# A change to a kernel

A Trainium2 kernel in raw Bass. Each change is traced through the code before it is run; then its result is given, and at the end why.

## The inputs

From the reference program:

~~~python
kernel_name = 'mk_prb_d1_jaxref_r8_7c9216'
~~~

The reference program's inputs, by name, type and shape:

~~~text
L0_attn_x: float32 [1, 2048, 256]
L0_attn_Wqkv: float32 [768, 256]
L0_attn_Wout: float32 [256, 256]
L0_ffn_gate_w: float32 [32, 256]
L0_ffn_w11: float32 [32, 128, 256]
L0_ffn_w33: float32 [32, 128, 256]
L0_ffn_w22: float32 [32, 256, 128]
L0_ffn_sw1: float32 [256, 256]
L0_ffn_sw2: float32 [256, 256]
L0_ffn_sw3: float32 [256, 256]
~~~

## The kernel

This version passes the check below. Parts that the changes do not touch are left out, as marked.

~~~python
from contextlib import ExitStack
import numpy as np
import concourse.bass as bass
from concourse import mybir
ALU = mybir.AluOpType
ACT = mybir.ActivationFunctionType
AX = mybir.AxisListType
F32 = mybir.dt.float32
BF16 = mybir.dt.bfloat16
I32 = mybir.dt.int32
U32 = mybir.dt.uint32
F16 = mybir.dt.float16
P = 128
T = 2048
NT = T // P
D = 256
DC = D // P
H = 16
DH = D // H
HG = 4
NG = H // HG
GW = HG * DH
E = 32
INTER = 128
# ... lines 25 to 27 left out
TOPK = 6
ROUTE_SCALE = 2.5
EPS = 1e-5
SLOT_TILES = T * TOPK // P + E
SLOTS = SLOT_TILES * P
ATTN_SCALE = DH ** -0.5
TERMS = 6
KQ = TERMS * DH
KM = KQ + 3
CH = 512
NCH = T // CH
TPC = CH // P
# ... lines 40 to 49 stand in the diff
GONE = -1e30
SENTINEL = 1e38
PICKED = 2e38
C_QK, C_V, C_G, C_U, C_L = 0, 2 * D, 3 * D, 4 * D, 5 * D
C_END = C_L + E
EARLY, LATE = slice(0, QT4), slice(QT4, NT)
HALF = NT // 2
def strips(g, c):
# ... lines 58 to 77 stand in the diff
        if t + 1 in tiles:
            order.append(("oT", t + 1))
        order.append(("oM", t))
    return order
# ... lines 82 to 87 left out
def whole_order():
    key_blocks = [(g, c, kb) for g in range(NG) for c in range(NCH) for kb in range(TPC * (c + 1))]
    scores, score_goals = [], [(0, 0)]
# ... lines 91 to 94 left out
    for g in range(1, NG):
        for c in range(NCH):
            scores += turns(g, c)
            scores += strips(g, c)
            if c == 1 and g + 1 < NG:
                scores.append(("prep", g + 1, 0))
# ... lines 101 to 115 stand in the diff
        nonlocal at
        at += 1
        for fill in fills:
            steps, goals, done = fill
            upto = len(steps) if everything else max(done, due(goals, at))
            for step in steps[done:upto]:
                order.append(step)
                if step[0] == "mx" and step == strips(step[1], step[2])[-1]:
                    order.append(("mc", *step[1:3]))
                    later.append((at + 2, ("mt", *step[1:3])))
            fill[2] = upto
# ... lines 127 to 145 stand in the diff
        some()
        pending = (g, c, kb)
# ... lines 148 to 168 stand in the diff
    MC_AT = places(order, lambda step: step[0] == "mc")
    with ExitStack() as ctx:
        def sb(name, shape, dt=F32):
            return ctx.enter_context(nc.sbuf_tensor(name, shape, dt))
        def sem(name):
            return ctx.enter_context(nc.semaphore(name))
        d_ring = [ctx.enter_context(nc.psum_tensor(f"vector_banks{i}", [P, 2, 512], F32)) for i in range(2)]
        bank = [d_ring[0][:, 0, :], d_ring[0][:, 1, :], d_ring[1][:, 0, :], d_ring[1][:, 1, :]]
        bank += [ctx.enter_context(nc.psum_tensor(f"bank{i}", [P, 512], F32)) for i in range(4, 8)]
        a_ring = bank[4:6]
        pv_bank, gu_bank = bank[6], bank[7]
        def carve(region, words):
            at = 0
            def take(shape, dt=F32):
                nonlocal at
                n = int(np.prod(shape[1:])) * (2 if dt in (BF16, F16) else 4) // 4
                part = region[0:shape[0], at:at + n]
                at += n
                assert at <= words
                if dt != F32:
                    part = part.bitcast(dt)
                if len(shape) == 3:
                    part = part.rearrange("p (a b) -> p a b", b=shape[2])
                elif len(shape) == 4:
                    part = part.rearrange("p (a b c) -> p a b c", b=shape[2], c=shape[3])
                return part
            return take
        turned = sb("turned", [P, 2 * HG * T])
        probs = sb("probs", [P, 4 * 2 * CH])
        QW = HG * T // 2
        before = carve(turned[:, 0:2 * QW], 2 * QW)
# ... lines 200 to 205 stand in the diff
        v_all = sb("v_all", [P, NT, D])
        o_all = v_all
        ident = sb("ident", [P, P])
        identb = sb("identb", [P, P], BF16)
# ... lines 210 to 220 left out
        xT = [before([P, DC, P]) for b in range(2)]
# ... lines 222 to 228 left out
        hT = [before([P, DC, P]) for b in range(2)]
        logit = routing([P, NT, E])
        sig = routing([P, NT, E])
        key = routing([P, NT, E])
        gx = routing([P, NT, G + TOPK_G])
        ex = routing([P, NT, E + 8 - TOPK])
# ... lines 235 to 249 stand in the diff
        ones_e = routing([P, E])
        cnt = routing([P, E], I32)
        pad = routing([P, E])
        ends = sb("ends", [P, E])
        tile_at = sb("tile_at", [P, 1])
        tile_i = sb("tile_i", [P, 1], I32)
        owner = sb("owner", [P, 1])
        owner_cmp = routing([P, E])
        owner_row = sb("owner_row", [1, P], I32)
# ... lines 259 to 265 stand in the diff
        def q_turned(rows, j, q0, w):
            return QK[rows, j * T + q0:j * T + q0 + w]
        def k_turned(par, rows, j, k0, w):
            at = (1 + par) * HG * T + j * T + k0
# ... lines 270 to 277 left out
        mneg = sb("mneg", [P, TPC * HG])
        mrem = sb("mrem", [P, TPC * HG])
        mcat = sb("mcat", [P, TPC * HG, 3], BF16)
        oT = sb("oT", [P, CH])
# ... lines 282 to 307 stand in the diff
            def load_x(tiles):
                sp.dma_start(res[:, tiles, :], x[tiles.start * P:tiles.stop * P, :].rearrange("(t p) d -> p t d", p=P)
                             ).then_inc(s["x_in"], 16)
            load_x(EARLY)
            for dst, src, width in ((C_QK, wqkvT, 3 * D), (C_G, sw1T, D), (C_U, sw3T, D), (C_L, gateT, E)):
                sp.dma_start(wcat[:, :, dst:dst + width],
                             src.rearrange("(c p) n -> p c n", p=P)).then_inc(s["w_in"], 16)
            sp.dma_start(cos_sb[:, :, :], cos.rearrange("(t p) n -> p t n", p=P)).then_inc(s["tables_in"], 16)
            sp.dma_start(sin_sb[:, :, :], sin.rearrange("(t p) n -> p t n", p=P)).then_inc(s["tables_in"], 16)
            sp.wait_ge(s["x_in"], 16)
            load_x(LATE)
            sp.dma_start(sw2[:, :, :], sw2T.rearrange("(c p) n -> p c n", p=P)).then_inc(s["w2_in"], 16)
# ... lines 320 to 344 stand in the diff
            for t in range(NT):
                sp.wait_ge(s["vector_bank_read"], D_AT["oM", t] + 1)
                sp.dma_start(out[t * P:(t + 1) * P, :], res[:, t, :]).then_inc(s["written"], 16)
# ... lines 348 to 354 stand in the diff
            gp.memset(mask_q[:, :], 0.0)
            gp.memset(mask_k[:, :], 0.0)
            gp.memset(triu[:, :], 1.0)
            gp.memset(onesb[:, :], 1.0)
            gp.memset(ones_e[:, :], 1.0)
            gp.memset(cat[1][:, :, :, KQ:KM], 1.0)
# ... lines 361 to 370 stand in the diff
                                 pattern=[[-1, P]], channel_multiplier=1)
            gp.affine_select(out=mask_q[:, :], in_=mask_q[:, :], compare_op=ALU.is_ge, fill=MASKED, base=0,
                             pattern=[[-1, P]], channel_multiplier=1)
            gp.affine_select(out=mask_k[:, :], in_=mask_k[:, :], compare_op=ALU.is_ge, fill=MASKED, base=0,
# ... lines 375 to 377 left out
            gp.tensor_copy(tile_at[:, :], tile_i[:, :]).then_inc(s["ident_made"], 1)
            places = (((0, 1, 4), (2, 3), 5), ((0, 2, 5), (1, 3), 4))
            def prepare(g, tiles, signal=True):
                left = rem[:, 0:tiles.stop - tiles.start, :, :]
                for c, (his, mids, lo) in zip(range(2), places):
# ... lines 383 to 393 left out
                    last = gp.tensor_tensor(part(lo), left, part(mids[0]), ALU.subtract)
                    gp.drain()
                if signal:
                    last.then_inc(s["parts_ready"], 1)
            for quarter in range(4):
                gp.wait_ge(s["qk_ready"], QT4 * (quarter + 1))
                prepare(0, slice(QT4 * quarter, QT4 * (quarter + 1)), quarter % 2 == 1)
            def prepare_next(g, half):
                for ring, full in ((A_AT, "scalar_bank_full"), (D_AT, "vector_bank_full")):
                    read = [ring[step] for c in (2 * half, 2 * half + 1) for step in turns(g - 1, c) if step in ring]
                    if read:
# ... lines 405 to 443 stand in the diff
            def copy(dst, src):
                return A(dst, src, ACT.Copy)
            def row_turned(t, b, early=False):
                act.wait_ge(s["xT_psum"], t + 1)
                if not early:
                    act.wait_ge(s["proj_done"], t - 1)
                copy(xT[b][:, :, :], bank[0][:, 0:D].rearrange("p (c n) -> p c n", n=P)).then_inc(s["xT_ready"], 1)
            def proj_read(t, b, early=False):
# ... lines 452 to 458 left out
                copy(logit[:, bass.ds(t, 1), :].rearrange("p a n -> p (a n)"), bank[5][:, D:D + E]).then_inc(s["proj_read"], 1)
# ... lines 460 to 464 left out
            def gate_exp(quarter):
                act.drain()
                A(sig[:, bass.ds(QT4 * quarter, QT4), :], logit[:, bass.ds(QT4 * quarter, QT4), :], ACT.Exp,
                  scale=-1.0).then_inc(s["sig_exp"], 1)
# ... lines 469 to 497 left out
            def attend(steps, pvs, score_steps):
                for step in steps:
                    n = A_AT.get(step)
                    if step[0] in ("q", "k") and n is not None:
                        kind, g, j, c = step
                        at, rows = (0, KQ) if kind == "q" else ((1 + parity(g)) * HG * T, KM)
# ... lines 504 to 509 left out
                    elif step[0] == "oe":
                        _, g, c = step
                        act.wait_ge(s["pv_done"], pvs)
                        before_it = [x for x in OE_AT if OE_AT[x] == OE_AT[step] - 1]
                        if before_it:
                            act.wait_ge(s["vector_bank_full"], D_AT["ot", before_it[0][1], before_it[0][2]] + 1)
                        copy(oT[:, :], pv_bank[:, :]).then_inc(s["o_read"], 1)
                    elif step[0] == "st":
                        _, g, c, kb, h = step
# ... lines 519 to 521 left out
                        act.wait_ge(s["scalar_bank_full"], n + 1)
                        if pvs >= 2:
                            act.wait_ge(s["pv_done"], pvs - (h >= 2))
                        A(PT[v // 2 % 4][:, v % 2, 0:width], a_ring[n % 2][:, 0:width], ACT.Exp).then_inc(s["scalar_bank_read"], 1)
# ... lines 526 to 556 stand in the diff
            def norm(t):
                row = res[:, bass.ds(t, 1), :].rearrange("p a n -> p (a n)")
                V.tensor_scalar(xn_all[:, t, :], row, mv[:, bass.ds(t, 1), 0], rstd[:, bass.ds(t, 1)],
                                ALU.subtract, ALU.mult).then_inc(s["xn_ready"], 1)
            def rope(t, b):
# ... lines 562 to 565 left out
                for c in range(2):
# ... lines 567 to 569 left out
                    for odd in range(2):
                        last = V.tensor_tensor(
# ... lines 572 to 610 left out
            def route(quarter):
# ... lines 612 to 638 left out
                V.tensor_scalar(pickb[:, tiles, :], ex[:, tiles, 0:E], PICKED, None, ALU.is_equal).then_inc(s["pick_ready"], 1)
# ... lines 640 to 643 left out
                V.tensor_reduce(wsum[:, tiles], wgt[:, tiles, :], AX.X, ALU.add)
                dve.drain()
                V.reciprocal(wsum[:, tiles], wsum[:, tiles])
# ... lines 647 to 667 stand in the diff
            shared_add(NT - 1)
            dve.drain()
            dve.wait_ge(s["ranks_done"], 1)
# ... lines 671 to 686 left out
            V.tensor_scalar(owner[:, :], owner[:, :], float(E - 1), None, ALU.min).then_inc(s["owner_ready"], 1)
            V.tensor_tensor(key[:, :, :], key[:, :, :], pick[:, :, :], ALU.mult)
            dve.drain()
# ... lines 690 to 719 stand in the diff
                    ring = d_ring[n % 2] if n is not None else None
                    if step[0] == "mx":
                        _, g, c, t, j, p = step
                        w = CH if p < c else (t % TPC + 1) * P
                        dve.wait_ge(s["vector_bank_full"], n + 1)
                        V.tensor_reduce(mpart[:, t % TPC, 2 * j:2 * j + 2, p], ring[:, :, 0:w], AX.X,
                                        ALU.max).then_inc(s["vector_bank_read"], 1)
                    elif step[0] == "k" and n is not None:
                        _, g, j, c = step
                        dve.wait_ge(s["vector_bank_full"], n + 1)
                        V.tensor_copy(two_heads((1 + parity(g)) * HG * T, slice(0, KM), j, c),
                                      ring[0:KM, 0, :].bitcast(BF16).rearrange("p (h q) -> p h q", q=CH)
                                      ).then_inc(s["vector_bank_read"], 1)
# ... lines 733 to 751 left out
                    elif step[0] == "oT":
                        t = step[1]
                        dve.wait_ge(s["vector_bank_full"], n + 1)
                        V.tensor_copy(otT[t % 2][:, :, :], ring[:, 0, 0:D].rearrange("p (c n) -> p c n", n=P)
                                      ).then_inc(s["vector_bank_read"], 1)
                    elif step[0] == "oM":
                        t = step[1]
                        dve.wait_ge(s["vector_bank_full"], n + 1)
                        dve.wait_ge(combined[t % TPC], 16 * TOPK * (t // TPC + 1))
                        V.tensor_tensor(res[:, t, :], res[:, t, :], ring[:, 0, 0:D], ALU.add).then_inc(s["vector_bank_read"], 1)
                    elif step[0] == "ot":
                        _, g, c = step
                        dve.wait_ge(s["vector_bank_full"], n + 1)
                        o4 = ring[:, 0, :].rearrange("p (t h v) -> p t h v", t=TPC, h=HG)
                        V.reciprocal(rden[:, :, :], o4[:, :, :, DH])
                        dve.drain()
# ... lines 768 to 794 stand in the diff
            def turn(dst, src, eye):
                return nc.tensor.transpose(dst, src, eye)
            def turn_row(t, first=False):
# ... lines 798 to 800 left out
                for c in range(DC):
                    last = turn(bank[0][:, c * P:(c + 1) * P], xn_all[:, t, c * P:(c + 1) * P], ident[:, :])
                last.then_inc(s["xT_psum"], 1)
            def proj(t, b, first=False, early=False):
# ... lines 805 to 808 left out
                for dst, c0, c1 in ((bank[1 + b], C_QK, C_V), (bank[3 + b], C_V, C_U), (bank[5], C_U, C_END)):
                    if c0 == C_U and not first:
                        pe.wait_ge(s["proj_read"], t)
                    for c in range(DC):
                        last = mm(dst[:, 0:c1 - c0], xT[b][:, c, :], wcat[:, c, c0:c1], start=c == 0, stop=c == DC - 1)
                last.then_inc(s["proj_done"], 1)
            def turn_hidden(t, b, first=False):
# ... lines 816 to 818 left out
                for c in range(DC):
                    last = turn(bank[7][:, c * P:(c + 1) * P], hb[b][:, c * P:(c + 1) * P], ident[:, :])
                last.then_inc(s["hT_psum"], 1)
            def shared_down(t, b, first=False):
# ... lines 823 to 825 left out
                for c in range(DC):
                    last = mm(bank[6][:, 0:D], hT[b][:, c, :], sw2[:, c, :], start=c == 0, stop=c == DC - 1)
# ... lines 828 to 855 left out
            def weights(k):
                if k not in expert_of:
                    expert_of[k] = pe.value_load(owner_row[0:1, k:k + 1])
                return expert_of[k]
            def attend(steps):
                for step in steps:
# ... lines 862 to 905 left out
                    elif step[0] == "st":
# ... lines 907 to 913 left out
                        if diag:
                            last = mm(ring[:, 0:P], identb[:, :], mask_k[:, :], start=False, stop=True)
                        last.then_inc(full, 1)
                    elif step[0] == "pv":
                        _, g, c, kb = step
# ... lines 919 to 925 left out
                        for h in range(HG):
                            last = mm(pv_bank[VW * h:VW * (h + 1), off:CH], V4[:, kb, h, :],
# ... lines 928 to 930 left out
                    elif step[0] == "ot":
                        _, g, c = step
                        pe.wait_ge(s["o_read"], OE_AT["oe", g, c] + 1)
                        for t in range(TPC):
                            last = turn(ring[:, 0, t * P:(t + 1) * P], oT[:, t * P:(t + 1) * P], ident[:, :])
                        last.then_inc(full, 1)
                    elif step[0] == "oT":
                        t = step[1]
                        pe.wait_ge(s["vector_bank_read"], D_AT["ot", NG - 1, t // TPC] + 1)
                        for c in range(DC):
                            last = turn(ring[:, 0, c * P:(c + 1) * P], o_all[:, t, c * P:(c + 1) * P], ident[:, :])
                        last.then_inc(full, 1)
                    elif step[0] == "oM":
                        t = step[1]
                        pe.wait_ge(s["vector_bank_read"], D_AT["oT", t] + 1)
# ... lines 946 to 980 stand in the diff
            for d in range(1, NT):
                mm(bank[2][:, d * E:], onesb[:, :], pk[:, 0:(NT - d) * E], start=False, stop=True, skip_group_check=True)
            for t in range(NT):
                last = mm(bank[3][:, 0:E], onesb[:, :], pickb[:, t, :], start=t == 0, stop=t == NT - 1)
            last.then_inc(s["ranks_done"], 1)
            pe.wait_ge(s["shared_added"], NT)
            attend(opening)
            pe.wait_ge(s["owner_ready"], 1)
# ... lines 989 to 995 stand in the diff
    ang = np.concatenate([ang, ang], axis=1).astype(np.float64)
    sign = np.where(np.arange(DH) % 2 == 0, -1.0, 1.0)
    c, n = np.cos(ang), np.sin(ang) * sign
# ... lines 999 to 1027 left out
~~~

## The check

Each version is built for the chip and then run in the instruction-level simulator with its race detector on. The run must end, and the outputs must be finite and agree with the reference within bounds. A version can fail by a data race, a semaphore race, a deadlock, NaN or inf, wrong values, a read of memory that it has not written, or a refusal by the build. The simulator fills memory that was never written with NaN and refuses most reads of bytes that still belong to an earlier tile. The race detector takes semaphore waits and drains, with what follows from them, as order. Queue order serves between TensorE's matmuls and transposes, except in the row-tile case below; on another engine it does not order a compute instruction's write after an earlier compute instruction's read, whatever the distance. It also counts as data races, when nothing orders them, two engines on one PSUM bank and 32-partition quadrant, reads included; two matmuls from different row tiles of one tiling mode into one bank and quadrant; and two Pool instructions in which different Q7 cores both read or both write the same 16 partitions, the cores being counted from each operand's start partition. A wait on an engine's compute instruction covers its earlier compute instructions. Most reads of SBUF or PSUM bytes last written under another tensor's name are refused, padding included.

## Change 1, to the kernel above

~~~diff
--- before.py
+++ after.py
@@ -40,10 +40,13 @@
 QT4 = NT // 4
 NB = 4
 FT = 4
-XR = 4
-BLOCKS = NG * TPC * NCH * (NCH + 1) // 2
-MOE_FROM, MOE_TO = 27, 122
-PROJECT_FROM = 150
+XR = 8
+HOT = 4
+XW = D + E
+AHEAD = 4
+TOKENS_FROM, TOKENS_TO = 4, 21
+EXPERTS_AT = (1, NCH - 1)
+PROJECT_FROM = 146
 VW = 32
 MASKED = -1e30
 SATURATED = 16.6355
@@ -58,20 +61,6 @@
     return [("mx", g, c, t, j, p) for t in range(TPC * c, TPC * c + TPC) for j in range(HG // 2) for p in range(c + 1)]
 def turns(g, c):
     return [(kind, g, j, c) for kind in ("q", "k") for j in range(HG // 2)]
-def experts():
-    order = []
-    for k in range(SLOT_TILES + 1):
-        if k < SLOT_TILES:
-            order.append(("xT", k))
-        if k:
-            order.append(("hT", k - 1))
-        if k < SLOT_TILES:
-            order.append(("gu", k))
-        if k:
-            order.append(("dn", k - 1))
-        if k < SLOT_TILES:
-            order.append(("gd", k))
-    return order
 def projections(tiles):
     order = [("oT", tiles[0])]
     for t in tiles:
@@ -101,15 +90,15 @@
         if g + 1 < NG:
             scores.append(("prep", g + 1, 1))
         score_goals.append((4 * (key_blocks.index((g, NCH - 1, 0)) - 1), len(scores)))
-    moe = experts()
-    moe_goals = [(0, 0), (4 * MOE_FROM, 0), (4 * MOE_TO, len(moe))]
+    tokens = [("tok", t) for t in range(NT)] + [("tokens",)]
+    token_goals = [(0, 0), (4 * TOKENS_FROM, 0), (4 * TOKENS_TO, len(tokens))]
     ready = NT - TPC
     ends = projections(range(ready))
     end_goals = [(0, 0), (4 * PROJECT_FROM, 0), (4 * (len(key_blocks) - 1), len(ends))]
     order = [step for c in range(NCH) for step in turns(0, c)]
     opening = len(order)
     order += strips(0, 0) + [("mc", 0, 0), ("mt", 0, 0)]
-    fills = [[scores, score_goals, 0], [moe, moe_goals, 0], [ends, end_goals, 0]]
+    fills = [[scores, score_goals, 0], [tokens, token_goals, 0], [ends, end_goals, 0]]
     later = []
     at = 0
     def some(everything=False):
@@ -127,19 +116,26 @@
         for when, step in [x for x in later if x[0] <= at]:
             order.append(step)
             later.remove((when, step))
+    def values(pending):
+        order.append(("pv", *pending))
+        if pending[2] == TPC * (pending[1] + 1) - 1:
+            order.append(("oe", *pending[:2]))
+            later.append((at + 4, ("ot", *pending[:2])))
+            if pending[1] == NCH - 1:
+                order.append(("v4", pending[0] + 1))
     pending = None
     for g, c, kb in key_blocks:
+        if (g, c, kb) == (*EXPERTS_AT, 0):
+            values(pending)
+            order.append(later.pop()[1])
+            pending = None
+            before = len(order)
         order.append(("st", g, c, kb, 0))
         some()
         order.append(("st", g, c, kb, 1))
         some()
         if pending:
-            order.append(("pv", *pending))
-            if pending[2] == TPC * (pending[1] + 1) - 1:
-                order.append(("oe", *pending[:2]))
-                later.append((at + 4, ("ot", *pending[:2])))
-                if pending[1] == NCH - 1:
-                    order.append(("v4", pending[0] + 1))
+            values(pending)
         order.append(("st", g, c, kb, 2))
         some()
         order.append(("st", g, c, kb, 3))
@@ -148,21 +144,20 @@
     some(True)
     assert not later
     order += [("pv", *pending), ("oe", *pending[:2]), ("ot", *pending[:2])]
-    return order[:opening], order[opening:] + projections(range(ready, NT))
+    return order[:opening], order[opening:before], order[before:] + projections(range(ready, NT))
 def places(order, belongs):
     return {step: n for n, step in enumerate(step for step in order if belongs(step))}
 def for_scalar(step):
-    return step[0] in ("st", "q", "hT", "dn") or step[0] == "k" and step[1] == 0
+    return step[0] in ("st", "q") or step[0] == "k" and step[1] == 0
 def for_vector(step):
-    return step[0] in ("mx", "mt", "ot", "oT", "oM", "xT") or step[0] == "k" and step[1] > 0
+    return step[0] in ("mx", "mt", "ot", "oT", "oM") or step[0] == "k" and step[1] > 0
 def parity(group):
     return group % 2
 def layer(nc, x, wqkvT, sw1T, sw3T, gateT, sw2T, woutT, wexp, cos, sin, out):
-    xn_dram = nc.dram_tensor("normed_rows", [T, D], F32, kind="Internal").ap()
-    tok_dram = nc.dram_tensor("slot_tokens", [SLOTS, 2], F32, kind="Internal").ap()
+    xn_dram = nc.dram_tensor("normed_rows", [T, XW], F32, kind="Internal").ap()
     yg_dram = nc.dram_tensor("expert_rows", [SLOTS, D], F32, kind="Internal").ap()
-    opening, attention = whole_order()
-    order = opening + attention
+    opening, early, late = whole_order()
+    order = opening + early + late
     A_AT, D_AT = places(order, for_scalar), places(order, for_vector)
     PV_AT = places(order, lambda step: step[0] == "pv")
     OE_AT = places(order, lambda step: step[0] == "oe")
@@ -200,6 +195,7 @@
         routing = carve(turned[:, 2 * QW:], 2 * QW)
         ffn = carve(turned[:, 3 * QW:], QW)
         before_probs = carve(probs, 4 * 2 * CH)
+        ffn_probs = carve(probs, 4 * 2 * CH)
         res = sb("res", [P, NT, D])
         xn_all = sb("xn_all", [P, NT, D])
         qk_all = sb("qk_all", [P, NT, 2 * D])
@@ -235,15 +231,17 @@
         top = routing([P, NT, 8])
         pick = routing([P, NT, E])
         pickb = routing([P, NT, E], BF16)
-        zeros = routing([P, SLOT_TILES * 2])
+        lo_hot = [routing([P, TOPK, P], F16) for b in range(HOT)]
+        hi_hot = [routing([P, TOPK, P], F16) for b in range(HOT)]
+        row_i = routing([P, P], I32)
+        count_from_0 = routing([P, P], F16)
+        count_from_1 = routing([P, P], F16)
+        token_i = routing([P, NT], I32)
+        token = routing([P, NT])
         hi_i = routing([P, NT, TOPK], U32)
         hi = routing([P, NT, TOPK])
-        token_i = routing([P, NT], U32)
-        pairs = sb("pairs", [P, NT, TOPK, 2])
-        place = routing([P, NT, TOPK])
-        place_i = sb("place_i", [P, NT, TOPK], U32)
+        lo1 = routing([P, NT, TOPK])
         wgt = routing([P, NT, E])
-        wsel = routing([P, NT, E])
         wsum = sb("wsum", [P, NT])
         triu = sb("triu", [P, P], BF16)
         onesb = sb("onesb", [P, P], BF16)
@@ -259,7 +257,8 @@
         ends_row = sb("ends_row", [1, E], I32)
         slot = sb("slot", [P, NT, 8])
         slot_i = sb("slot_i", [P, NT, TOPK], U32)
-        slot_rows = sb("slot_rows", [P, SLOT_TILES, 2])
+        tok_i = sb("tok_i", [P, SLOT_TILES], U32)
+        slot_w = sb("slot_w", [P, SLOT_TILES])
         cat = [sb("cat_q", [P, NT, HG, KQ], BF16), sb("cat_k", [P, NT, HG, KM], BF16)]
         rem = sb("rem", [P, HALF, HG, DH])
         QK = turned[:, :].bitcast(BF16)
@@ -282,26 +281,26 @@
         rden = sb("rden", [P, TPC, HG])
         wt = xn_all[:, 0:NB * 3, :].rearrange("p (b a) d -> p b (a d)", b=NB)
         wt_flat = xn_all[:, 0:NB * 3, :].rearrange("p a d -> p (a d)")
-        xg = xn_all[:, NB * 3:NB * 3 + XR, :]
-        xgT = [ffn([P, DC, P]) for b in range(2)]
-        eth = [ffn([P, INTER]) for b in range(2)]
-        em = [ffn([P, INTER]) for b in range(2)]
-        eh = [ffn([P, INTER]) for b in range(2)]
-        ehT = [ffn([P, P]) for b in range(2)]
-        ysb = [ffn([P, FT, D]) for b in range(2)]
-        otT = [xgT[b] for b in range(2)]
-        names = """x_in w_in tables_in w2_in xn_stored ident_made zeros_made zeroed
+        xg = ffn([P, XR, XW])
+        otT = [ffn([P, DC, P]) for b in range(2)]
+        xgT = [ffn_probs([P, DC, P]) for b in range(2)]
+        eth = [ffn_probs([P, INTER]) for b in range(2)]
+        em = [ffn_probs([P, INTER]) for b in range(2)]
+        eh = [ffn_probs([P, INTER]) for b in range(2)]
+        ehT = [ffn_probs([P, P]) for b in range(2)]
+        ysb = [ffn_probs([P, FT, D]) for b in range(2)]
+        names = """x_in w_in tables_in w2_in xn_stored ident_made counts_made
             var_ready root_ready xn_ready qk_ready xT_psum xT_ready proj_done rope_done proj_read act_ready hT_psum hT_ready
             shared_done shared_added
             sig_exp pick_ready ranks_done owner_ready owner_psum owner_row_ready plan_ready slots_ready
-            token_pairs_made pairs_ready scattered slot_rows_in
+            routed weights_stored hot_made hot_used tok_ready slot_w_made
             parts_ready vector_bank_full vector_bank_read scalar_bank_full scalar_bank_read
             v4_ready mcat_ready pv_done o_read
-            gu_done gate_ready exp_h_ready weights_in written""".split()
+            exp_x_psum exp_x_ready gu_done gate_ready exp_h_ready exp_hT_psum exp_hT_ready y_done y_read weights_in written""".split()
         s = {n: sem(n) for n in names}
         rows_in = [sem(f"rows_in{b}") for b in range(XR)]
         y_stored = [sem(f"y_stored{b}") for b in range(2)]
-        combined = [sem(f"combined{b}") for b in range(TPC)]
+        combined = [sem(f"combined{b}") for b in range(AHEAD)]
         block = ctx.enter_context(nc.Block())
         @block.sync
         def _(sp):
@@ -320,25 +319,23 @@
             sp.dma_start(wout[:, :, :], woutT.rearrange("(c p) n -> p c n", p=P)).then_inc(s["w2_in"], 16)
             for quarter in range(4):
                 sp.wait_ge(s["xn_ready"], QT4 * (quarter + 1))
-                sp.dma_start(xn_dram[quarter * QT4 * P:(quarter + 1) * QT4 * P, :].rearrange("(t p) d -> p t d", p=P),
-                             xn_all[:, quarter * QT4:(quarter + 1) * QT4, :]).then_inc(s["xn_stored"], 16)
-            sp.wait_ge(s["zeros_made"], 1)
-            sp.dma_start(tok_dram.rearrange("(p n) a -> p (n a)", p=P), zeros[:, :]).then_inc(s["zeroed"], 16)
+                rows = xn_dram[quarter * QT4 * P:(quarter + 1) * QT4 * P, :].rearrange("(t p) d -> p t d", p=P)
+                sp.dma_start(rows[:, :, 0:D], xn_all[:, quarter * QT4:(quarter + 1) * QT4, :]).then_inc(s["xn_stored"], 16)
+                sp.wait_ge(s["routed"], quarter + 1)
+                sp.dma_start(rows[:, :, D:XW], wgt[:, quarter * QT4:(quarter + 1) * QT4, :]).then_inc(s["weights_stored"], 16)
             def load(e, b, first=False):
                 if not first:
-                    end = sp.value_load(ends_row[0:1, bass.ds(e - NB, 1)], min_val=1, max_val=SLOT_TILES + 2)
+                    end = sp.value_load(ends_row[0:1, bass.ds(e - NB, 1)], min_val=1, max_val=SLOT_TILES + 1)
                 if not first or b:
                     sp.wait_ge(s["weights_in"], 16 * e)
                 if not first:
-                    sp.wait_ge(s["gu_done"], end)
+                    sp.wait_ge(s["y_done"], end)
                     e = sp.snap(e, min_val=0, max_val=E - 1)
                 sp.dma_start(wt[:, b, :], wexp[bass.ds(e, 1), :, :].rearrange("e p n -> (e p) n")).then_inc(s["weights_in"], 16)
             sp.wait_ge(s["plan_ready"], 1)
             sp.wait_ge(s["xn_stored"], 16 * 4)
             for b in range(NB):
                 load(b, b, True)
-            sp.wait_ge(s["scattered"], 16 * NT * TOPK)
-            sp.dma_start(slot_rows[:, :, :], tok_dram.rearrange("(p n) a -> p n a", p=P)).then_inc(s["slot_rows_in"], 16)
             with sp.Fori(1, E // NB) as i:
                 for b in range(NB):
                     load(NB * i + b, b)
@@ -348,7 +345,6 @@
             sp.wait_ge(s["written"], 16 * NT)
         @block.gpsimd
         def _(gp):
-            gp.memset(zeros[:, :], 0.0).then_inc(s["zeros_made"], 1)
             gp.memset(V4[:, :, :, :], 0.0)
             gp.memset(ident[:, :], 0.0)
             gp.memset(identb[:, :], 0.0)
@@ -361,10 +357,14 @@
             gp.memset(gx[:, :, G:], SENTINEL)
             gp.memset(ex[:, :, E:], SENTINEL)
             gp.iota(tile_i[:, :], [[0, 1]], base=0, channel_multiplier=P)
+            gp.iota(row_i[:, :], [[1, P]], base=0, channel_multiplier=0)
             gp.iota(token_i[:, :], [[P, NT]], base=0, channel_multiplier=1)
             gp.drain()
-            gp.tensor_copy(pairs[:, :, :, :].bitcast(U32)[:, :, :, 0], token_i[:, :].unsqueeze(2).to_broadcast([P, NT, TOPK])
-                           ).then_inc(s["token_pairs_made"], 1)
+            gp.tensor_copy(count_from_0[:, :], row_i[:, :])
+            gp.tensor_copy(token[:, :], token_i[:, :])
+            gp.drain()
+            gp.tensor_scalar(count_from_1[:, :], count_from_0[:, :], 1.0, None, ALU.add)
+            gp.drain()
             gp.memset(V4[:, :, :, DH:DH + 1], 1.0)
             for m in (ident, identb):
                 gp.affine_select(out=m[:, :], in_=m[:, :], compare_op=ALU.not_equal, fill=1.0, base=0,
@@ -405,39 +405,53 @@
                         gp.wait_ge(s[full], max(read) + 1)
                 prepare(g, slice(HALF * half, HALF * (half + 1)))
             prepare_next(1, 0)
-            gp.wait_ge(s["pairs_ready"], 1)
-            gp.wait_ge(s["token_pairs_made"], 1)
-            gp.wait_ge(s["zeroed"], 16)
+            gp.wait_ge(s["slots_ready"], 1)
             for t in range(NT):
+                if t >= HOT:
+                    gp.wait_ge(s["hot_used"], t - HOT + 1)
                 for j in range(TOPK):
-                    gp.indirect_dma_start(tok_dram, bass.IndirectOffsetOnAxis(ap=place_i[:, t, j:j + 1], axis=0),
-                                          pairs[:, t, j, :], None).then_inc(s["scattered"], 16)
+                    gp.tensor_scalar(lo_hot[t % HOT][:, j, :], count_from_1[:, :], lo1[:, t, j:j + 1], None, ALU.is_equal)
+                    last = gp.tensor_scalar(hi_hot[t % HOT][:, j, :], count_from_0[:, :], hi[:, t, j:j + 1],
+                                            token[:, t:t + 1], ALU.is_equal, ALU.mult)
+                last.then_inc(s["hot_made"], 1)
             prepare_next(1, 1)
-            def gather(n):
+            prepare_next(2, 0)
+            prepare_next(2, 1)
+            gp.wait_ge(s["xn_stored"], 16 * 4)
+            gp.wait_ge(s["weights_stored"], 16 * 4)
+            gp.wait_ge(s["tok_ready"], 1)
+            gp.wait_ge(s["plan_ready"], 1)
+            def take_weights(n):
+                e = gp.value_load(owner_row[0:1, n:n + 1], min_val=0, max_val=E - 1)
+                gp.wait_ge(rows_in[n % XR], 16 * (n // XR + 1))
+                gp.tensor_copy(slot_w[:, n:n + 1], xg[:, n % XR, bass.ds(D + e, 1)]).then_inc(s["slot_w_made"], 1)
+            for n in range(SLOT_TILES):
+                if n >= XR:
+                    gp.wait_ge(s["exp_x_psum"], n - XR + 1)
+                    gp.wait_ge(s["slot_w_made"], n - XR + 1)
                 gp.indirect_dma_start(xg[:, n % XR, :], None, xn_dram,
-                                      bass.IndirectOffsetOnAxis(ap=slot_rows[:, n, 0:1].bitcast(U32), axis=0)
-                                      ).then_inc(rows_in[n % XR], 16)
-            gp.wait_ge(s["xn_stored"], 16 * 4)
-            gp.wait_ge(s["slot_rows_in"], 16)
-            for n in range(XR):
-                gather(n)
-            for step in attention:
-                if step[0] == "prep":
-                    prepare_next(*step[1:])
-                elif step[0] == "xT" and step[1] + XR < SLOT_TILES:
-                    gp.wait_ge(s["vector_bank_full"], D_AT[step] + 1)
-                    gather(step[1] + XR)
+                                      bass.IndirectOffsetOnAxis(ap=tok_i[:, n:n + 1], axis=0)).then_inc(rows_in[n % XR], 16)
+                if n >= 3:
+                    take_weights(n - 3)
+            for n in range(SLOT_TILES - 3, SLOT_TILES):
+                take_weights(n)
             for h in range(2):
                 gp.wait_ge(y_stored[h], 16 * (SLOT_TILES // (2 * FT)))
             gp.wait_ge(s["shared_added"], NT)
-            for t0 in range(0, NT, TPC):
+            def combine(tiles):
                 for j in range(TOPK):
-                    for t in range(t0, t0 + TPC):
-                        if t0 or j:
-                            gp.wait_ge(combined[t % TPC], 16 * (TOPK * (t // TPC) + j))
+                    for t in tiles:
+                        if t >= AHEAD or j:
+                            gp.wait_ge(combined[t % AHEAD], 16 * (TOPK * (t // AHEAD) + j))
                         gp.indirect_dma_start(res[:, t, :], None, yg_dram,
                                               bass.IndirectOffsetOnAxis(ap=slot_i[:, t, j:j + 1], axis=0),
-                                              compute_op=ALU.add).then_inc(combined[t % TPC], 16)
+                                              compute_op=ALU.add).then_inc(combined[t % AHEAD], 16)
+            combine(range(0, 4))
+            combine(range(4, 8))
+            prepare_next(3, 0)
+            combine(range(8, 12))
+            prepare_next(3, 1)
+            combine(range(12, 16))
         @block.scalar
         def _(act):
             A = nc.scalar.activation
@@ -526,31 +540,40 @@
                     elif step[0] == "v4":
                         act.wait_ge(s["pv_done"], pvs)
                         take_v(step[1])
-                    elif step[0] == "gu":
-                        k = step[1]
-                        act.wait_ge(s["gu_done"], k + 1)
-                        if k >= 2:
-                            act.wait_ge(s["exp_h_ready"], k - 1)
-                        g0 = k % 2 * 2 * INTER
-                        A(eth[k % 2][:, :], gu_bank[:, g0:g0 + INTER], ACT.Tanh, scale=0.5).then_inc(s["gate_ready"], 1)
-                    elif step[0] == "hT":
-                        k = step[1]
-                        act.wait_ge(s["scalar_bank_full"], n + 1)
-                        copy(ehT[k % 2][:, :], a_ring[n % 2][:, 0:P]).then_inc(s["scalar_bank_read"], 1)
-                    elif step[0] == "dn":
-                        k = step[1]
-                        h = k // FT % 2
-                        act.wait_ge(s["scalar_bank_full"], n + 1)
-                        if k % FT == 0 and k >= 2 * FT:
-                            act.wait_ge(y_stored[h], 16 * (k // (2 * FT)))
-                        copy(ysb[h][:, k % FT, :], a_ring[n % 2][:, 0:D]).then_inc(s["scalar_bank_read"], 1)
-                        if k % FT == FT - 1:
-                            act.wait_ge(s["scalar_bank_read"], n + 1)
-                            act.dma_start(yg_dram[(k - FT + 1) * P:(k + 1) * P, :].rearrange("(a p) d -> p a d", p=P),
-                                          ysb[h][:, :, :]).then_inc(y_stored[h], 16)
+                return pvs, score_steps
             attend(opening, 0, 0)
             take_v(0)
-            attend(attention, 0, 0)
+            pvs, score_steps = attend(early, 0, 0)
+            def gate(n):
+                act.wait_ge(s["gu_done"], n + 1)
+                if n >= 2:
+                    act.wait_ge(s["exp_h_ready"], n - 1)
+                A(eth[n % 2][:, :], bank[2 + n % 2][:, 0:INTER], ACT.Tanh, scale=0.5).then_inc(s["gate_ready"], 1)
+            def turn(n):
+                act.wait_ge(s["exp_hT_psum"], n + 1)
+                if n >= 2:
+                    act.wait_ge(s["y_done"], n)
+                copy(ehT[n % 2][:, :], bank[4 + n % 2][:, 0:P]).then_inc(s["exp_hT_ready"], 1)
+            def keep_y(n):
+                h = n // FT % 2
+                act.wait_ge(s["y_done"], n + 2)
+                if n % FT == 0 and n >= 2 * FT:
+                    act.wait_ge(y_stored[h], 16 * (n // (2 * FT)))
+                copy(ysb[h][:, n % FT, :], bank[6 + n % 2][:, 0:D]).then_inc(s["y_read"], 1)
+                if n % FT == FT - 1:
+                    act.wait_ge(s["y_read"], n + 1)
+                    act.dma_start(yg_dram[(n - FT + 1) * P:(n + 1) * P, :].rearrange("(a p) d -> p a d", p=P),
+                                  ysb[h][:, :, :]).then_inc(y_stored[h], 16)
+            for n in range(SLOT_TILES + 3):
+                if 1 <= n <= SLOT_TILES:
+                    gate(n - 1)
+                if 2 <= n <= SLOT_TILES + 1:
+                    turn(n - 2)
+                if n >= 3:
+                    keep_y(n - 3)
+            for h in range(2):
+                act.wait_ge(y_stored[h], 16 * (SLOT_TILES // (2 * FT)))
+            attend(late, pvs, score_steps)
         @block.vector
         def _(dve):
             V = nc.vector
@@ -647,21 +670,23 @@
                 dve.drain()
                 V.scalar_tensor_tensor(out=wgt[:, tiles, :], in0=wgt[:, tiles, :], scalar=0.5 * ROUTE_SCALE,
                                        in1=wsum[:, tiles].unsqueeze(2).to_broadcast([P, QT4, E]),
-                                       op0=ALU.mult, op1=ALU.mult)
+                                       op0=ALU.mult, op1=ALU.mult).then_inc(s["routed"], 1)
             statistics(EARLY, 1)
             dve.wait_ge(s["ident_made"], 1)
-            norm(0)
-            norm(1)
+            for t in range(4):
+                norm(t)
             dve.wait_ge(s["tables_in"], 16 * 2)
             for t in range(NT):
-                if t + 2 < NT:
-                    norm(t + 2)
+                if 2 <= t < NT - 4:
+                    norm(t + 4)
                 rope(t, t % 2)
                 shared_act(t, t % 2, t < 2)
                 if t >= 2:
                     shared_add(t - 2)
                 if t == 1:
                     statistics(LATE, 2)
+                    norm(4)
+                    norm(5)
                 if t % QT4 == QT4 - 1:
                     route(t // QT4)
             shared_add(NT - 2)
@@ -690,30 +715,18 @@
             for t in range(NT):
                 V.max(out=slot[:, t, :], in_=key[:, t, :])
             dve.drain()
-            V.tensor_scalar(slot_i[:, :, :], slot[:, :, 0:TOPK], 1.0, None, ALU.subtract).then_inc(s["slots_ready"], 1)
+            V.tensor_scalar(slot_i[:, :, :], slot[:, :, 0:TOPK], 1.0, None, ALU.subtract)
             dve.drain()
             V.tensor_scalar(hi_i[:, :, :], slot_i[:, :, :], P.bit_length() - 1, None, ALU.arith_shift_right)
             dve.drain()
             V.tensor_scalar(hi[:, :, :], hi_i[:, :, :], 1.0, None, ALU.mult)
             dve.drain()
-            V.scalar_tensor_tensor(out=place[:, :, :], in0=hi[:, :, :], scalar=-float(P), in1=slot[:, :, 0:TOPK],
-                                   op0=ALU.mult, op1=ALU.add)
-            dve.drain()
-            V.tensor_scalar(place[:, :, :], place[:, :, :], 1.0, float(SLOT_TILES), ALU.subtract, ALU.mult)
-            dve.drain()
-            V.tensor_tensor(place_i[:, :, :], place[:, :, :], hi[:, :, :], ALU.add)
-            for j in range(TOPK):
-                V.tensor_tensor(wsel[:, :, :], key[:, :, :], slot[:, :, j:j + 1].to_broadcast([P, NT, E]), ALU.is_equal)
-                dve.drain()
-                V.tensor_tensor(wsel[:, :, :], wsel[:, :, :], wgt[:, :, :], ALU.mult)
-                dve.drain()
-                last = V.tensor_reduce(pairs[:, :, j, 1], wsel[:, :, :], AX.X, ALU.add)
-                dve.drain()
-            last.then_inc(s["pairs_ready"], 1)
+            V.scalar_tensor_tensor(out=lo1[:, :, :], in0=hi[:, :, :], scalar=-float(P), in1=slot[:, :, 0:TOPK],
+                                   op0=ALU.mult, op1=ALU.add).then_inc(s["slots_ready"], 1)
             dve.wait_ge(s["owner_psum"], 1)
             V.tensor_copy(owner_row[0:1, :], bank[3][0:1, 256:256 + P]).then_inc(s["owner_row_ready"], 1)
             dve.drain()
-            V.tensor_scalar(ends_row[0:1, :], ends[0:1, :], 1.0 / P, 2.0, ALU.mult, ALU.add).then_inc(s["plan_ready"], 1)
+            V.tensor_scalar(ends_row[0:1, :], ends[0:1, :], 1.0 / P, 1.0, ALU.mult, ALU.add).then_inc(s["plan_ready"], 1)
             def attend(steps):
                 for step in steps:
                     n = D_AT.get(step)
@@ -768,27 +781,32 @@
                         V.tensor_tensor(o_all[:, TPC * c:TPC * (c + 1), g * GW:(g + 1) * GW].rearrange("p t (h d) -> p t h d", d=DH),
                                         o4[:, :, :, 0:DH], rden[:, :, :].unsqueeze(3).to_broadcast([P, TPC, HG, DH]),
                                         ALU.mult).then_inc(s["vector_bank_read"], 1)
-                    elif step[0] == "xT":
-                        k = step[1]
-                        dve.wait_ge(s["vector_bank_full"], n + 1)
-                        if k >= 2:
-                            dve.wait_ge(s["gu_done"], k - 1)
-                        V.tensor_copy(xgT[k % 2][:, :, :], ring[:, 0, 0:D].rearrange("p (c n) -> p c n", n=P)
-                                      ).then_inc(s["vector_bank_read"], 1)
-                    elif step[0] == "gd":
-                        k = step[1]
-                        g0 = k % 2 * 2 * INTER
-                        dve.wait_ge(s["gate_ready"], k + 1)
-                        if k >= 2:
-                            dve.wait_ge(s["scalar_bank_full"], A_AT["hT", k - 2] + 1)
-                        V.scalar_tensor_tensor(out=em[k % 2][:, :], in0=eth[k % 2][:, :], scalar=1.0, in1=gu_bank[:, g0:g0 + INTER],
-                                               op0=ALU.add, op1=ALU.mult)
-                        dve.drain()
-                        V.scalar_tensor_tensor(out=eh[k % 2][:, :], in0=em[k % 2][:, :], scalar=slot_rows[:, k, 1:2],
-                                               in1=gu_bank[:, g0 + INTER:g0 + 2 * INTER],
-                                               op0=ALU.mult, op1=ALU.mult).then_inc(s["exp_h_ready"], 1)
-            dve.wait_ge(s["zeroed"], 16)
-            attend(attention)
+                    elif step[0] == "tokens":
+                        dve.wait_ge(s["hot_used"], NT)
+                        V.tensor_copy(tok_i[:, :], gu_bank[:, 0:SLOT_TILES]).then_inc(s["tok_ready"], 1)
+            attend(early)
+            def rows(n):
+                dve.wait_ge(s["exp_x_psum"], n + 1)
+                if n >= 2:
+                    dve.wait_ge(s["gu_done"], n - 1)
+                V.tensor_copy(xgT[n % 2][:, :, :], bank[n % 2][:, 0:D].rearrange("p (c n) -> p c n", n=P)).then_inc(s["exp_x_ready"], 1)
+            def gated(n):
+                dve.wait_ge(s["gate_ready"], n + 1)
+                if n >= 2:
+                    dve.wait_ge(s["exp_hT_psum"], n - 1)
+                V.scalar_tensor_tensor(out=em[n % 2][:, :], in0=eth[n % 2][:, :], scalar=1.0, in1=bank[2 + n % 2][:, 0:INTER],
+                                       op0=ALU.add, op1=ALU.mult)
+                dve.wait_ge(s["slot_w_made"], n + 1)
+                dve.drain()
+                V.scalar_tensor_tensor(out=eh[n % 2][:, :], in0=em[n % 2][:, :], scalar=slot_w[:, n:n + 1],
+                                       in1=bank[2 + n % 2][:, INTER:2 * INTER],
+                                       op0=ALU.mult, op1=ALU.mult).then_inc(s["exp_h_ready"], 1)
+            for n in range(SLOT_TILES + 1):
+                if n < SLOT_TILES:
+                    rows(n)
+                if n:
+                    gated(n - 1)
+            attend(late)
         @block.tensor
         def _(pe):
             mm = nc.tensor.matmul
@@ -946,35 +964,13 @@
                         for c in range(DC):
                             last = mm(ring[:, 0, 0:D], otT[t % 2][:, c, :], wout[:, c, :], start=c == 0, stop=c == DC - 1)
                         last.then_inc(full, 1)
-                    elif step[0] == "xT":
-                        k = step[1]
-                        pe.wait_ge(rows_in[k % XR], 16 * (k // XR + 1))
-                        for c in range(DC):
-                            last = turn(ring[:, 0, c * P:(c + 1) * P], xg[:, k % XR, c * P:(c + 1) * P], ident[:, :])
-                        last.then_inc(full, 1)
-                    elif step[0] == "gu":
-                        k = step[1]
-                        e = weights(k)
-                        pe.wait_ge(s["vector_bank_read"], D_AT["xT", k] + 1)
-                        pe.wait_ge(s["weights_in"], (e & (E - 1)) * 16 + 16)
-                        if k >= 2:
-                            pe.wait_ge(s["exp_h_ready"], k - 1)
-                        at = e % NB * (3 * D)
-                        g0 = k % 2 * 2 * INTER
-                        for c in range(DC):
-                            last = mm(gu_bank[:, g0:g0 + 2 * INTER], xgT[k % 2][:, c, :], wt_flat[:, bass.ds(at + c * D, D)],
-                                      start=c == 0, stop=c == DC - 1)
-                        last.then_inc(s["gu_done"], 1)
-                    elif step[0] == "hT":
-                        k = step[1]
-                        pe.wait_ge(s["exp_h_ready"], k + 1)
-                        turn(ring[:, 0:P], eh[k % 2][:, :], ident[:, :]).then_inc(full, 1)
-                    elif step[0] == "dn":
-                        k = step[1]
-                        at = weights(k) % NB * (3 * D)
-                        pe.wait_ge(s["scalar_bank_read"], A_AT["hT", k] + 1)
-                        mm(ring[:, 0:D], ehT[k % 2][:, :], wt_flat[:, bass.ds(at + 2 * D, D)],
-                           start=True, stop=True).then_inc(full, 1)
+                    elif step[0] == "tok":
+                        t = step[1]
+                        pe.wait_ge(s["hot_made"], t + 1)
+                        for j in range(TOPK):
+                            last = mm(gu_bank[:, 0:SLOT_TILES], lo_hot[t % HOT][:, j, :], hi_hot[t % HOT][:, j, :],
+                                      start=t == 0 and j == 0, stop=t == NT - 1 and j == TOPK - 1)
+                        last.then_inc(s["hot_used"], 1)
             pe.wait_ge(s["pick_ready"], 4)
             pk = pickb[:, :, :].rearrange("p t e -> p (t e)")
             mm(bank[2][:, :], triu[:, :], pk, start=True, stop=True, skip_group_check=True)
@@ -989,7 +985,47 @@
             mm(bank[3][0:1, 256:256 + P], owner[:, 0:1], ident[:, :], start=True, stop=True).then_inc(s["owner_psum"], 1)
             pe.wait_ge(s["owner_row_ready"], 1)
             pe.wait_ge(s["plan_ready"], 1)
-            attend(attention)
+            attend(early)
+            pe.wait_ge(s["vector_bank_read"], 1 + max(D_AT[step] for step in early if step in D_AT))
+            pe.wait_ge(s["scalar_bank_read"], 1 + max(A_AT[step] for step in early if step in A_AT))
+            pe.wait_ge(s["o_read"], 1 + max(OE_AT[step] for step in early if step in OE_AT))
+            pe.wait_ge(s["tok_ready"], 1)
+            def rows(n):
+                pe.wait_ge(rows_in[n % XR], 16 * (n // XR + 1))
+                for c in range(DC):
+                    last = turn(bank[n % 2][:, c * P:(c + 1) * P], xg[:, n % XR, c * P:(c + 1) * P], ident[:, :])
+                last.then_inc(s["exp_x_psum"], 1)
+            def gate_up(n):
+                e = weights(n)
+                pe.wait_ge(s["exp_x_ready"], n + 1)
+                pe.wait_ge(s["weights_in"], (e & (E - 1)) * 16 + 16)
+                at = e % NB * (3 * D)
+                for c in range(DC):
+                    last = mm(bank[2 + n % 2][:, 0:2 * INTER], xgT[n % 2][:, c, :], wt_flat[:, bass.ds(at + c * D, D)],
+                              start=c == 0, stop=c == DC - 1)
+                last.then_inc(s["gu_done"], 1)
+            def hidden(n):
+                pe.wait_ge(s["exp_h_ready"], n + 1)
+                turn(bank[4 + n % 2][:, 0:P], eh[n % 2][:, :], ident[:, :]).then_inc(s["exp_hT_psum"], 1)
+            def down(n):
+                at = weights(n) % NB * (3 * D)
+                pe.wait_ge(s["exp_hT_ready"], n + 1)
+                if n >= 2:
+                    pe.wait_ge(s["y_read"], n - 1)
+                mm(bank[6 + n % 2][:, 0:D], ehT[n % 2][:, :], wt_flat[:, bass.ds(at + 2 * D, D)],
+                   start=True, stop=True).then_inc(s["y_done"], 1)
+            pe.sem_inc(s["y_done"], 1)
+            for n in range(SLOT_TILES + 3):
+                if n < SLOT_TILES:
+                    rows(n)
+                if 1 <= n <= SLOT_TILES:
+                    gate_up(n - 1)
+                if 2 <= n <= SLOT_TILES + 1:
+                    hidden(n - 2)
+                if n >= 3:
+                    down(n - 3)
+            pe.wait_ge(s["y_read"], SLOT_TILES)
+            attend(late)
 def rope_tables():
     inv = (np.float32(1.0) / np.float32(10000.0) ** (np.arange(0, DH, 2, dtype=np.float32) / np.float32(DH))).astype(np.float32)
     ang = np.outer(np.arange(T, dtype=np.float32), inv).astype(np.float32)
~~~

### Trace

1. Hunks in order.
   - Constants: XR 8, HOT 4, XW 288, AHEAD 4, token and expert positions; `experts()` removed.
   - `whole_order`: `tok`/`tokens` fill, `values()`, a cut before key block (1,3,0), three returned lists.
   - Rings lose xT, hT and dn. `xn_dram` widens to 288 columns; `tok_dram` goes.
   - Buffers: hot tables, counters, `lo1` in `routing`; `tok_i`, `slot_w` in SBUF; `xg`, `otT` in `ffn`; the expert buffers move to `probs`. Semaphores change.
   - SP: weights stored beside the rows; load waits on `y_done`.
   - Pool: counters, hot tables, gathers, `take_weights`, combine interleaved with prepare.
   - ACT, DVE, PE: a separate expert phase between `attend(early)` and `attend(late)`; norm order; token matmuls in `gu_bank`.

2. Order. g=0 has 4+8+12+16 = 40 blocks; (1,3,0) is block 64. The g=1 score goal is at 4*(64-1) = 252, so all `turns(1,*)` and strips fall before the cut. At the cut, `values(pending)` emits pv and oe of (1,2), appends its `ot` to `later`, and `later.pop()[1]` takes that same last entry. `mt(1,3)` comes due at two steps after its `mc`, by 254, before 256. A few steps of group 2 (4/160 of 98, rounded up to three: two q turns and one k turn) may land in early; `prepare_next(2,0)` runs before the gathers and needs only `turns(1,*)`, so no cycle arises there.

3. ACT counters. `pvs` and `score_steps` are returned and passed on. At block 64, pvs is 64 for h=0, and all 64 pv steps were emitted before, so `wait_ge(s["pv_done"], pvs)` can be met. The printed heads of the DVE and PE `attend` start directly with the loop, with no counters to lose.

4. Token math. `lo1 = slot - 128*hi` is lo+1 for a 1-based slot, matched with `count_from_1`; hi is matched with `count_from_0` and multiplied by the token. Tokens reach 2047, exact in fp16. Output [lo, tile] lands in `gu_bank[:, 0:128]`, a group opened once at t=0, j=0 and closed at t=15, j=5. Bank 7 has no other writer in early now. Both pointer scalars, `hi` and `token`, are F32 and so share one dtype, as the Trainium skill's page on the Vector engine's scalar operands asks there of two in one instruction. DVE reads after `hot_used` reaches 16.

5. Do the hot tables overlap K of parity 1? QW is 4096 words. `routing` starts at 2*QW, and parity 1 fills its first 4096 words. Logit, sig, key, gx, ex, top, pick and pickb take about 3100 words, so `lo_hot[0]` starts near there and overlaps. DVE writes `k(1,...)`; its `tokens` step, due by at=84, waits `hot_used` 16. Group 0's strips fill the score list first. Lines 91 to 94 are left out, but only the `range(1, NG)` loop is printed as adding `turns(1,c)`. On that order the DVE wait covers the reads.

6. Does `xg` overwrite live routing bytes? `ffn` starts at routing word 4096 and `xg` takes 8*288 = 2304 words, to 6400. The hot tables, `row_i` and part of `count_from_0` lie there. Pool gathers after `tok_ready`, which follows `hot_used` 16 and thus `hot_made` 16. `wgt` lies after 3072 words of hot tables; its DMA reads are covered by `weights_stored` 64. `otT` ends at ffn word 2816 and is written later still, behind the PE.

7. Expert buffers in `probs`: 512 + 768 + 256 + 2048 = 3584 words of 4096. The first writer, DVE `rows(0)`, waits `exp_x_psum`, which PE raises after its pv reads and after `scalar_bank_read`. In late, ACT writes PT after both `y_stored` reach 256 and after `scalar_bank_full`, behind `pe.wait_ge(s["y_read"], SLOT_TILES)`. DVE's reads of eth and em feed that chain.

8. Banks on PE, iteration m: rows(m), gate_up(m-1), hidden(m-2), down(m-3).
   - rows(n) reuses bank n%2; gate_up(n-2), an iteration earlier, waited `exp_x_ready` n-1.
   - gate_up(n) reuses bank 2+n%2; hidden(n-2) waited `exp_h_ready` n-1, and gated had waited the ACT read through `gate_ready`.
   - hidden(n) reuses 4+n%2; down(n-2) waited `exp_hT_ready` n-1.
   - down(n) waits `y_read` n-1.
   The skill's PSUM page makes two engines on one bank and quadrant a collision, reads included; ACT and DVE on bank 2+n%2 are serialized by `gate_ready`.

9. SBUF reuse. xgT waits `gu_done` n-1; eth waits `exp_h_ready` n-1; em and eh wait `exp_hT_psum` n-1, which covers DVE's own earlier read; ehT waits `y_done` n. Since `sem_inc` puts y_done at 1, after down(n) it is n+2, so n means down(n-2). ysb at n=8 waits `y_stored[0]` 16. Each closes.

10. Gathers. n=8 reuses slot 0 and waits `exp_x_psum` 1 and `slot_w_made` 1; take_weights(0) ran at n=3. n=127 waits 120 on both, and take(119) ran at n=122. Final takes cover 125 to 127. PE and Pool both passed `rows_in` before the next increment of that slot.

11. Could weights deadlock? Load e waits `y_done >= ends/P + 1`, which is down of the last tile of expert e-4. gate_up(n) is issued after down(n-3), y_done n-1. With expert e starting at tile n and one or more tiles in each of e-3 to e-1, ends is at most n-3, so n-2 suffices. Experts average 384 rows, three tiles; empties are not expected. `end` at most 129 equals the final y_done.

12. Norm. Tiles 0 to 3 first, 4 and 5 after `statistics(LATE, 2)`, 6 to 15 at t=2 to 11: each once and never later than before. Does `statistics` order rstd for the immediate norm(4)? Its body is left out, but `statistics(EARLY, 1)` is followed by norm(0) with only the unrelated `ident_made` wait, so the helper must carry that order.

13. Pool later: combine(0..8), then `prepare_next(3,0)`, which waits late `turns(2,...)`. Late PE can reach those without group 3. `oM` waits `combined[t%4]` at 96*(t//4+1), matching six adds per tile. No cycle. `slot_i` is covered by `slots_ready` on the later `lo1` instruction.

14. Weights per slot: `wgt` rows sit at columns 256 to 287 of the gathered row, and `bass.ds(D + e, 1)` picks the owner's. Padding slots use token 0 and are never combined, so finite junk there is harmless.

15. Legality and space: SBUF names shrink (768+384+1024 bytes out, 512+512 in). No Pool operand is in PSUM. Semaphores stay under the 256 on the core, of which some are reserved. Is `sem_inc` unordered with the matmul increments? Both come from PE, and it is issued before the first down.

16. Forecast: no fault found. The riskiest access is `xg` and K written over the hot tables, closed by `dve.wait_ge(s["hot_used"], NT)` with `gp.wait_ge(s["tok_ready"], 1)`. The remaining doubt lies in left-out lines.

Verdict before the run: it passes the check (chance of passing: 77 in 100).

### Result

The version passed the check. It also gave the right result on a Trainium2 chip.

## Why change 1 passed

A near version read memory that it had not written, or went out of bounds:

~~~text
RuntimeError: Attempt to read data for sbuf tensor res (id: 8) accessed memory that's uninitialized
~~~

From that version to this one:

~~~diff
--- before.py
+++ after.py
@@ -678,5 +678,5 @@
             dve.wait_ge(s["tables_in"], 16 * 2)
             for t in range(NT):
-                if t + 4 < NT:
+                if 2 <= t < NT - 4:
                     norm(t + 4)
                 rope(t, t % 2)
@@ -686,4 +686,6 @@
                 if t == 1:
                     statistics(LATE, 2)
+                    norm(4)
+                    norm(5)
                 if t % QT4 == QT4 - 1:
                     route(t // QT4)
~~~

`norm(t)` reads `res[:, bass.ds(t, 1), :]`. SP fills `res` in two loads: `load_x(EARLY)`, tiles 0 to 3, then, after `sp.wait_ge(s["x_in"], 16)`, `load_x(LATE)`, tiles 4 to 15. The change runs the norms up to four tiles ahead, so the easiest break is a late row normalised before its load is awaited.

`if 2 <= t < NT - 4:` keeps `norm(t + 4)` out of trips 0 and 1, and `norm(4)` and `norm(5)` stand after `statistics(LATE, 2)` at t = 1. Trips 2 to 11 then take tiles 6 to 15. The body of `statistics` is left out; its second argument is likely the count of `x_in` loads it waits for.

The near version had `if t + 4 < NT:`, so t = 0 ran `norm(4)` before `statistics(LATE, 2)`. Its run stopped on an uninitialized read of `res`. The message names the tensor, not the instruction; but the two versions differ only in where `norm(4)` and `norm(5)` stand, so the reader is one of these, and `norm(4)` is issued first. The kernel before the change used `norm(t + 2)`, which reached tile 4 only at t = 2, after the statistics of t = 1.

The rule comes from the check: a version can fail by a read of memory that it has not written. The version shown also gave the right result on a chip.

The trace in hindsight. The forecast was right. Step 12 is the one that decides: it places "4 and 5 after `statistics(LATE, 2)`" and 6 to 15 at t = 2 to 11, which recounts correctly. It tested that order for `rstd` only, and did not say that `res` tiles 4 to 15 arrive by the second load; step 16 named another access as riskiest.

Step 5's "about 3100 words" and its order of K writes rest on left-out lines (`G`, `TOPK_G`, lines 91 to 94), as does step 12's `statistics`. Step 11's "empties are not expected" is a guess about the data. Step 6's "part of `count_from_0`" rests on the same sum: counted from exactly 3100 words, all of `count_from_0` and part of `count_from_1` would lie under `xg`; the waits that cover them are the same. The pass settles these doubts for the inputs tested.

To carry over. When a change lengthens the look-ahead of a loop over tiles loaded in parts, list for the first trips which tile each call reads and check that a wait that covers that tile's load is issued earlier on the same engine.
